# A change to a kernel

A Trainium2 kernel in raw Bass. Each change is traced through the code before it is run; then its result is given, and at the end why.

## The inputs

From the reference program:

~~~python
kernel_name = 'mk_gnn_ffn_d1_gnn_r8_6ff0ff'
~~~

The reference program's inputs, by name, type and shape:

~~~text
x: float32 [6250, 512]
src: int32 [100000]
dst: int32 [100000]
edge_attr_8: float32 [100000, 8]
L0_gnn_W: float32 [512, 512]
L0_gnn_b: float32 [512]
L0_gnn_w_att_src: float32 [8, 64]
L0_gnn_w_att_dst: float32 [8, 64]
L0_ffn_Wa: float32 [3, 160, 160]
L0_ffn_ba: float32 [3, 160]
L0_ffn_Ws: float32 [3, 160, 160]
L0_ffn_bs: float32 [3, 160]
~~~

## The kernel

This version passes the check below. Parts that the changes do not touch are left out, as marked.

~~~python
# ... lines 1 to 3 stand in the diff
from concourse import mybir
F32 = mybir.dt.float32
I32 = mybir.dt.int32
BF16 = mybir.dt.bfloat16
ALU = mybir.AluOpType
ACT = mybir.ActivationFunctionType
AX = mybir.AxisListType.X
P = 128
N, D, HEADS, E = 6250, 512, 8, 100000
HD = D // HEADS
SLOPE = 0.2
EPS = 1e-5
NODE_TILES = -(-N // P)
NODES = NODE_TILES * P
ROWS = NODES + P
NOWHERE = NODES
DC = D // P
HALF = D // 2 + HEADS // 2
ROW = 2 * HALF
GROUP = 7
GROUP_EDGES = P * GROUP
GROUPS = -(-E // GROUP_EDGES)
EDGE_TILES = GROUPS * GROUP
SLOTS = 6
EARLY_GROUPS = 2
# ... lines 29 to 37 stand in the diff
SAFE_WIDTH = 64.0
GE = 160
REM = GE - P
RESULT, CARRY_OUT = 100, 101
NIB_A, NIB_B, OP_ADD_IN, OP_SUB_IN = 0, 1, 35, 36
X_OP_ADD, X_OP_SUB = 105, 106
OPS_AT = 16
PAIRS = OPS_AT + 18
COMBOS = [(0, 0), (0, 1), (1, 0), (1, 1)]
# ... lines 47 to 52 stand in the diff
    return rows.rearrange("p (a w) -> p a w", a=2)[:, :, 0:D // 2].rearrange("p a (h d) -> p a h d", d=HD)
def row_halves(rows):
    return rows.rearrange("p (a w) -> p a w", a=2)[:, :, 0:D // 2]
def row_heads(rows):
    return rows.rearrange("p (a w) -> p a w", a=2)[:, :, D // 2:HALF]
def rows_heads(rows):
    return rows.rearrange("p k (a w) -> p k a w", a=2)[:, :, :, D // 2:HALF]
def by_half(heads):
    return heads.rearrange("p (a h) -> p a h", a=2)
def tiles_by_half(heads):
    return heads.rearrange("p k (a h) -> p k a h", a=2)
def wide(values):
# ... lines 65 to 96 left out
def gather_group(pool, t, keep, g, freed=None):
    for j in range(GROUP):
# ... lines 99 to 103 left out
        ).then_inc(keep["s_g"][g % SLOTS], 16)
def project(nc, top, banks, t, keep):
    with ExitStack() as ctx:
        def sb(name, shape, dt=F32):
            return ctx.enter_context(nc.sbuf_tensor(name, shape, dt))
# ... lines 109 to 116 stand in the diff
        w1_rest = late_slot[:, 5 * P:10 * P].rearrange("p (u m) -> p u m", m=P)
        w1_half = late_slot[:, 10 * P:25 * P].bitcast(BF16).rearrange("p (i u m) -> p i u m", i=6, m=P)
        w1_part = [w1_half[:, i, :, :] for i in range(3)]
        w1_sum = [w1_half[:, 3 + i, :, :] for i in range(2)]
        w1_pick = sb("w1_pick", [PAIRS, 3])
        eps = keep["eps"]
        bias = sb("bias", [P, D])
# ... lines 124 to 126 left out
        xT = sb("xT", [P, X, DC, P])
        less_mean = sb("less_mean", [P, X, 1])
        spare = sb("spare", [P, D])
        squares = sb("squares", [P, X, 1])
# ... lines 131 to 137 stand in the diff
        steps = sb("steps", [P, GROUPS - 1])
        over = sb("over", [P, GROUPS])
        least = sb("least", [P, GROUPS])
        spread = sb("spread", [P, SPREAD])
# ... lines 142 to 150 left out
        bases = keep["bases"]
# ... lines 152 to 155 left out
        s_part, s_zero, s_eps = sem("part_set"), sem("zeros_set"), sem("eps_set")
        s_ztab = sem("zeros_stored")
        s_x = [sem(f"x_loaded{i}") for i in range(X)]
        s_xT = [sem(f"xT_loaded{i}") for i in range(X)]
        s_out = [sem(f"hrow_stored{i}") for i in range(R)]
# ... lines 161 to 163 left out
        gathered, s_g = keep["gathered"], keep["s_g"]
        def filled(n, slots):
            return 16 * (n // slots + 1)
        with nc.Block() as block:
            @block.sync
            def _(sp):
# ... lines 170 to 179 left out
                def store_parts(b):
                    sp.wait_ge(d["split"], 5 * (b + 1))
                    rows = t["shifts"][b * BATCH * P:(b + 1) * BATCH * P, :]
# ... lines 183 to 228 left out
                for b in range(NODE_TILES // BATCH - 2, NODE_TILES // BATCH):
                    sp.wait_ge(s_ptab[b % 2], filled(b, 2))
            @block.gpsimd
            def _(pool):
# ... lines 233 to 238 stand in the diff
                        pool.wait_ge(d["esrc"], n - 1)
                        pool.wait_ge(d["edst"], n - 1)
                    pool.wait_ge(d["row"], n + 1)
# ... lines 242 to 251 left out
            def _(dve):
# ... lines 253 to 255 left out
                def scale(n):
# ... lines 257 to 264 left out
                def leaky(n):
                    dve.wait_ge(d["leak"], n + 1)
                    values = row_halves(hrow[:, n % R, :])
# ... lines 268 to 277 left out
                def split(b):
                    whole = keep["edst"][:, b * BATCH * HEADS:(b + 1) * BATCH * HEADS].rearrange("p (n h) -> p n h", h=HEADS)
                    hi, mid, lo = (parts3[:, b % 2, :, i, :] for i in range(3))
                    left = rest[:, b % 2, :, :]
                    dve.wait_ge(d["edst"], (b + 1) * BATCH)
                    if b >= 2:
                        dve.wait_ge(s_ptab[b % 2], filled(b - 2, 2))
                    nc.vector.tensor_copy(hi, whole).then_inc(d["split"], 1)
                    dve.wait_ge(d["split"], 5 * b + 1)
                    nc.vector.tensor_tensor(left, whole, hi, ALU.subtract).then_inc(d["split"], 1)
                    dve.wait_ge(d["split"], 5 * b + 2)
                    nc.vector.tensor_copy(mid, left).then_inc(d["split"], 1)
                    dve.wait_ge(d["split"], 5 * b + 3)
                    nc.vector.tensor_tensor(left, left, mid, ALU.subtract).then_inc(d["split"], 1)
                    dve.wait_ge(d["split"], 5 * b + 4)
                    nc.vector.tensor_copy(lo, left).then_inc(d["split"], 1)
                chained = 0
                def chain(ins):
                    nonlocal chained
                    chained += 1
                    ins.then_inc(d["chain"], 1)
                def after_chain():
                    dve.wait_ge(d["chain"], chained)
                def edges(step):
                    at = 2 * HEADS
# ... lines 303 to 318 left out
                    elif step == 4:
# ... lines 320 to 325 left out
                        chain(nc.vector.tensor_tensor(over[:, 0:GROUPS - 1], over[:, 0:GROUPS - 1], steps[:, :],
                                                      ALU.subtract))
                    elif step == 5:
                        after_chain()
# ... lines 330 to 335 stand in the diff
                                                      None, ALU.add))
                def highest_of(first, last):
                    return esrc[:, first:last, :, :].rearrange("p n s h -> p (s h) n")
                for c in range(DC):
                    dve.wait_ge(d["mean"], 1)
                    nc.vector.tensor_tensor(wc[:, c, :], wt[:, c, :], ps_mean[:, :], ALU.subtract).then_inc(d["wc"], 1)
# ... lines 342 to 378 left out
                chain(nc.vector.tensor_reduce(keep["general"][:, :], excess[:, :], AX, ALU.max))
# ... lines 380 to 400 left out
            def _(pe):
# ... lines 402 to 423 left out
            def _(act):
                def measure(n):
                    act.wait_ge(s_x[n % X], filled(n, X))
                    nc.scalar.activation(spare[:, :], xt[:, n % X, :], ACT.Copy, scale=-1.0 / D,
                                         accum_out=less_mean[:, n % X, :]).then_inc(d["centre"], 1)
                    act.wait_ge(d["centre"], n + 1)
                    nc.scalar.activation(spare[:, :], xt[:, n % X, :], ACT.Square, bias=less_mean[:, n % X, :],
                                         accum_out=squares[:, n % X, :]).then_inc(d["squares"], 1)
                    act.wait_ge(d["squares"], n + 1)
                    if n >= X:
                        act.wait_ge(d["rstd"], n - X + 1)
                    nc.scalar.activation(std[:, n % X, :], squares[:, n % X, :], ACT.Sqrt, bias=eps[:, 0:1],
                                         scale=1.0 / D).then_inc(d["std"], 1)
# ... lines 437 to 455 left out
def attend_any(nc, top, banks, t, keep, branch_semaphores):
    with ExitStack() as ctx:
        def sb(name, shape, dt=F32):
            return ctx.enter_context(nc.sbuf_tensor(name, shape, dt))
        def sem(name):
            branch_semaphores.append(top.enter_context(nc.semaphore(name)))
            return branch_semaphores[-1]
        before = sb("before", [P, P])
# ... lines 464 to 496 left out
        s_src, s_dst, s_dc, s_put = sem("src_idx_set"), sem("dst_idx_set"), sem("dcol_set"), sem("put_idx_set")
# ... lines 498 to 501 left out
        done = {k: sem("any_" + k) for k in names}
        chain = "same earlier n_earlier put_f score e tile_max coef".split()
        s_chain = sem("any_chain")
        s_scaled = sem("any_scaled")
        with nc.Block() as block:
# ... lines 507 to 621 left out
            def _(act):
# ... lines 623 to 626 left out
            def _(pe):
# ... lines 628 to 641 left out
def attend_windows(nc, top, psum, t, keep, branch_semaphores):
    with ExitStack() as ctx:
        def sb(name, shape, dt=F32):
            return ctx.enter_context(nc.sbuf_tensor(name, shape, dt))
        def sem(name):
            return branch_semaphores.pop() if branch_semaphores else top.enter_context(nc.semaphore(name))
# ... lines 648 to 650 left out
        Q = 3
        PARTS = 3 * HEADS
        gathered, s_g = keep["gathered"], keep["s_g"]
# ... lines 654 to 662 left out
        summed = sb("summed", [P, Q, ROW])
        carried = sb("carried", [P, GROUPS - 1])
        ident16 = sb("w_ident16", [P, P], BF16)
# ... lines 666 to 671 stand in the diff
        s_put = [sem(f"w_stored{i}") for i in range(Q)]
        s_win = [sem(f"w_window_loaded{i}") for i in range(M)]
        names = ("member member_t memberT edge_dst at_dst raised shift score leaky diff ex coef msg sums evac").split()
        d = {k: sem("w_" + k) for k in names}
# ... lines 676 to 684 left out
        def stage(g, do):
            if 0 <= g < GROUPS:
                do(g)
        with nc.Block() as block:
            @block.sync
            def _(sp):
# ... lines 691 to 697 left out
                def store(g):
                    base = base_of(g)
                    if g >= 1:
                        sp.wait_ge(s_put[(g - 1) % Q], 16 * ((g - 1) // Q + 1))
                    sp.wait_ge(d["evac"], g + 1)
                    sp.dma_start(t["agg"][bass.ds(base, P), :], summed[:, g % Q, :]).then_inc(s_put[g % Q], 16)
# ... lines 704 to 709 stand in the diff
            def _(pool):
                for g in range(EARLY_GROUPS, GROUPS):
# ... lines 712 to 714 left out
            def _(dve):
# ... lines 716 to 749 left out
                def messages(g):
# ... lines 751 to 757 left out
                    for j in range(GROUP):
                        values = row_values(gathered[:, s, j, :])
# ... lines 760 to 765 stand in the diff
                dve.wait_ge(s_no_kept, 1)
                for u in rounds(5, 0):
                    stage(u, scores)
# ... lines 769 to 774 stand in the diff
                    pe.wait_ge(d["member"], g + 1)
                    if g >= 1:
# ... lines 777 to 817 left out
            def _(act):
# ... lines 819 to 830 left out
                def evacuate(g):
                    act.wait_ge(d["sums"], GROUP * (g + 1))
# ... lines 833 to 878 stand in the diff
        subbed = sb("subbed", [P, C, 3])
        value = sb("value", [P, C, 3])
# ... lines 881 to 883 left out
        hot = sb("hot", [P, C, 2, 16])
        carry = sb("carry", [P, C])
        layer = banks[0:5]
# ... lines 887 to 899 stand in the diff
        def tiles(c):
            return min(c * C, NODE_TILES)
        def rounds(lead, drain):
            return range(-lead, ALL + drain)
# ... lines 904 to 909 stand in the diff
                def load_x(c, k):
# ... lines 911 to 923 stand in the diff
                    sp.wait_ge(d["tail"], TAIL_STEPS * (c + 1))
                    if k == C:
                        sp.dma_start(t["out"][c * C * P:(c + 1) * C * P, :].rearrange("(k p) n -> p k n", p=P),
                                     res[:, c % R, :, :]).then_inc(s_out[c % R], 16)
                    else:
# ... lines 929 to 936 stand in the diff
            @block.gpsimd
            def _(pool):
                def add_x(c, k):
# ... lines 940 to 953 stand in the diff
                    pool.wait_ge(d["choose"], done + 2)
                    nc.gpsimd.tensor_tensor(both[:, 0:k, 1], both[:, 0:k, 0], add, ALU.mult).then_inc(d["choose"], 1)
                    pool.wait_ge(d["choose"], done + 3)
                    nc.gpsimd.tensor_tensor(picks[:, c % F, 0:k, 1], both[:, 0:k, 0], both[:, 0:k, 1], ALU.subtract
                                            ).then_inc(d["choose"], 1)
                    pool.wait_ge(d["choose"], done + 4)
                    nc.gpsimd.tensor_tensor(active[:, c % F, 0:k], picks[:, c % F, 0:k, 0], picks[:, c % F, 0:k, 1],
                                            ALU.add).then_inc(d["choose"], 1)
                    pool.wait_ge(d["choose"], done + 5)
                    nc.gpsimd.tensor_tensor(active2[:, c % F, 0:k], active[:, c % F, 0:k], active[:, c % F, 0:k],
# ... lines 964 to 970 stand in the diff
                    act.wait_ge(d["mean_var"], tiles(c + 1))
                    if c >= 2:
                        act.wait_ge(d["rstd"], c - 1)
                    nc.scalar.activation(std[:, c % 2, 0:k], mean_var[:, c % 2, 0:k, 1], ACT.Sqrt, bias=eps[:, 0:1]
                                         ).then_inc(d["std"], 1)
                def normal(c, k):
                    act.wait_ge(d["affine"], 2 * (c + 1))
                    if c >= 2:
                        act.wait_ge(d["hits"], tiles(c - 1))
# ... lines 980 to 986 stand in the diff
                    act.wait_ge(d["affine"], 2 * (c + 1))
# ... lines 988 to 994 stand in the diff
                    act.wait_ge(d["feats_t"], c + 1)
                    if c >= 2:
                        act.wait_ge(d["mm1"], 5 * (c - 1))
                    nc.scalar.activation(featsT[:, c % 2, 0:k * P], feats_t[0:PAIRS, 0:k * P], ACT.Copy
                                         ).then_inc(d["featsT"], 1)
# ... lines 1000 to 1012 left out
                def keep_outs(c, k):
                    act.wait_ge(d["wide"], c + 1)
                    nc.scalar.activation(outsT[:, 0:k * P], y3[:, 0:k * P], ACT.Copy).then_inc(d["outsT"], 1)
                nc.scalar.activation(ident16[:, :], keep["ident"][:, :], ACT.Copy).then_inc(s_i16, 1)
                for c in rounds(2, 1):
# ... lines 1018 to 1027 stand in the diff
                def transpose(c, k):
                    pe.wait_ge(d["ops"], 5 * (c + 1))
                    pe.wait_ge(d["nibbles"], tiles(c + 1))
# ... lines 1031 to 1050 left out
                def layer2_tiles(c, k):
                    w = k * P
                    for g in range(4):
                        part = slice(REM * g, REM * (g + 1))
# ... lines 1055 to 1057 left out
                    for g in range(4):
                        part = slice(REM * g, REM * (g + 1))
# ... lines 1060 to 1062 left out
                def layer3_wide(c, k):
# ... lines 1064 to 1070 left out
                    nc.tensor.matmul(y3[0:32, 0:w], w3[:, 4, :], h2[:, 4, 0:w], start=False, stop=True
                                     ).then_inc(d["wide"], 1)
                def layer3_fold(c, k):
                    pe.wait_ge(d["outsT"], c + 1)
                    for j in range(k):
# ... lines 1076 to 1082 stand in the diff
                    if c < ALL:
                        layer1(c, size(c), (0, 1, 2, 3))
                    stage(c - 1, layer3_wide)
                    if c < ALL:
                        layer1(c, size(c), (4,))
                    stage(c + 1, transpose)
                    stage(c, layer2_wide)
                    stage(c - 1, layer3_fold)
                    stage(c, layer2_tiles)
            @block.vector
# ... lines 1093 to 1113 stand in the diff
                    for j in range(k):
                        nc.vector.bn_aggr(mean_var[:, c % 2, j, :], stats[:, j, :]).then_inc(d["mean_var"], 1)
                def affine(c, k):
                    dve.wait_ge(d["std"], c + 1)
                    if c >= 2:
                        dve.wait_ge(d["y"], tiles(c - 1))
                        dve.wait_ge(d["res"], tiles(c - 1))
                    nc.vector.reciprocal(rstd[:, c % 2, 0:k], std[:, c % 2, 0:k]).then_inc(d["rstd"], 1)
                    dve.wait_ge(d["rstd"], c + 1)
                    nc.vector.scalar_tensor_tensor(offset[:, c % 2, 0:k], mean_var[:, c % 2, 0:k, 0], -1.0,
# ... lines 1124 to 1169 stand in the diff
                    dve.wait_ge(d["y3"], c + 1)
                    nc.vector.tensor_tensor(v3[:, 0:k, :], y3[:, 0:8 * k].rearrange("p (k o) -> p k o", o=8),
                                            b3[:, :].unsqueeze(1).to_broadcast([P, k, 8]), ALU.add
                                            ).then_inc(d["tail"], 1)
# ... lines 1174 to 1187 left out
                    nc.vector.tensor_scalar_add(shifted[:, 0:k, :], clipped[:, 0:k, :], ROUNDER).then_inc(d["tail"], 1)
                    dve.wait_ge(d["tail"], done + 6)
                    nc.vector.tensor_scalar_add(rounded[:, 0:k, :], shifted[:, 0:k, :], -ROUNDER).then_inc(d["tail"], 1)
                    dve.wait_ge(d["tail"], done + 7)
                    dve.wait_ge(d["res"], tiles(c + 1))
# ... lines 1193 to 1198 left out
                    for j in range(k):
                        place = res[:, c % R, j, 128:160]
                        dve.wait_ge(d["hot"], tiles(c) + j + 1)
                        nc.vector.scalar_tensor_tensor(place, hot[:, j, :, :].rearrange("p a b -> p (a b)"),
                                                       active2[:, c % F, j:j + 1], place, ALU.mult, ALU.add
                                                       ).then_inc(d["placed"], 1)
# ... lines 1205 to 1221 stand in the diff
    "x": (NODES, D), "xT": (NODE_TILES, P, DC, P), "wt": (D, D), "bias": (P, D), "w_both": (P, 2, D), "ident": (P, P),
    "first_dst": (P, GROUPS),
    "src": (P, GROUPS, GROUP), "dst": (P, GROUPS, GROUP), "node_no": (P, P), "dist": (P, EDGE_TILES, HEADS), "before": (P, P),
    "w1": (PAIRS, 5, P), "w1_pick": (PAIRS, 3), "w2": (P, 13, P), "w3": (P, 5, 32), "fold": (P, 8), "b2": (P, 5), "b3": (P, 8),
    "countdown": (P, 64), "digits": (P, 2, 16),
}
def program(nc, t):
    with ExitStack() as top:
        def sb(name, shape, dt=F32):
            return top.enter_context(nc.sbuf_tensor("k_" + name, shape, dt))
        keep = {
# ... lines 1233 to 1236 left out
            "bases": sb("bases", [P, GROUPS]),
            "bases_int": sb("bases_int", [1, GROUPS], I32),
            "eps": sb("eps", [P, 1]),
# ... lines 1240 to 1242 left out
            "fold": sb("fold", [P, 8]),
            "b2": sb("b2", [P, 5]),
# ... lines 1245 to 1250 stand in the diff
            "general": sb("general", [P, 1], I32),
            "ident": top.enter_context(nc.sbuf_tensor("ident", [P, P], F32)),
            "edst": top.enter_context(nc.sbuf_tensor("edst", [P, NODE_TILES * HEADS], F32)),
        }
        psum = top.enter_context(nc.psum_tensor("bank", [P, 8, 512], F32))
        banks = [psum[:, i, :] for i in range(8)]
        t["h"] = nc.dram_tensor("table_h", (ROWS, ROW), F32).ap()
        t["agg"] = nc.dram_tensor("table_agg", (ROWS, ROW), F32).ap()
# ... lines 1259 to 1274 stand in the diff
    a["x"] = np.zeros((NODES, D), np.float32)
    a["x"][:N] = x
    a["wt"] = L0_gnn_W.T
# ... lines 1278 to 1301 left out
    for g, (net, pos) in enumerate(COMBOS):
        w, b = nets[net]
        last = slice(REM * g, REM * (g + 1))
        for part in range(3):
            rows = [(4 * part + pos, w[0][:, NIB_A]), (4 * part + 2 + pos, w[0][:, NIB_B]), (12 + part, b[0])]
            for i in range(3):
                at = OPS_AT + 6 * i + 2 * part
# ... lines 1309 to 1320 left out
        for out, row in outs:
# ... lines 1322 to 1325 left out
    a["countdown"] = np.broadcast_to(np.tile(16.0 - np.arange(16), 4).astype(np.float32), (P, 64))
# ... lines 1327 to 1335 left out
    for name, shape in SHAPES.items():
# ... lines 1337 to 1342 left out
~~~

## The check

Each version is built for the chip and then run in the instruction-level simulator with its race detector on. The run must end, and the outputs must be finite and agree with the reference within bounds. A version can fail by a data race, a semaphore race, a deadlock, NaN or inf, wrong values, a read of memory that it has not written, or a refusal by the build. The simulator fills memory that was never written with NaN and refuses most reads of bytes that still belong to an earlier tile.

## Change 1, to the kernel above

~~~diff
--- before.py
+++ after.py
@@ -1,3 +1,4 @@
+import math
 from contextlib import ExitStack
 import concourse.bass as bass
 import numpy as np
@@ -29,9 +30,13 @@
 EARLY_TILES = 40
 BATCH = 7
 DIST_PIECES = 8
-MEASURES = 5
+MEASURES = 6
+AHEAD = 2
+READY = 60
+FRONT_ROUND = 68
+FRONT_STEP = 12
 SPREAD = 2 * HEADS + MEASURES
-SPREAD_DONE = 19
+SPREAD_DONE = 20
 TINY = 1e-30
 FAR = 1 << 20
 LOWEST = -3e38
@@ -47,6 +52,8 @@
 OUTS = 6
 CHUNK = 4
 CHUNKS = NODE_TILES // CHUNK
+X_SLOTS, AGG_SLOTS, OUT_SLOTS = 4, 2, 4
+HEAD = 112
 CHOOSE_STEPS = 6
 TAIL_STEPS = 9
 def row_values(rows):
@@ -109,8 +116,7 @@
         def sem(name):
             return top.enter_context(nc.semaphore(name))
         X, R, B = 4, 6, 4
-        wt = sb("wt", [P, DC, D])
-        wc = sb("wc", [P, DC, D])
+        wt, wc = (keep["x_ahead"][:, i, :, :] for i in range(2))
         part = sb("part", [P, P])
         late_slot = keep["gathered"][0:PAIRS, SLOTS - 1, :, :].rearrange("p j w -> p (j w)")
         w1_raw = late_slot[:, 0:5 * P].rearrange("p (u m) -> p u m", m=P)
@@ -131,7 +137,7 @@
         std = sb("std", [P, X, 1])
         rstd = sb("rstd", [P, X, 1])
         hrow = sb("hrow", [P, R, ROW])
-        prod = sb("prod", [P, 2, 2, D])
+        prod = keep["agg_ahead"][:, :, 0:D].rearrange("p (s w) d -> p s w d", s=2)
         esrc = sb("esrc", [P, NODE_TILES, 2, HEADS])
         parts3 = sb("parts3", [P, 2, BATCH, 3, HEADS], BF16)
         rest = sb("parts_rest", [P, 2, BATCH, HEADS])
@@ -233,6 +239,9 @@
                 nc.gpsimd.memset(part[:, :], 1.0 / D).then_inc(s_part, 1)
                 nc.gpsimd.memset(eps[:, :], EPS).then_inc(s_eps, 1)
                 nc.gpsimd.memset(zeros[:, :], 0.0).then_inc(s_zero, 1)
+                nc.gpsimd.memset(keep["feats"][:, :, :, 12:15], 1.0).then_inc(s_zero, 1)
+                nc.gpsimd.memset(keep["feats"][:, :, :, 15:16], 0.0).then_inc(s_zero, 1)
+                pool.wait_ge(s_zero, 3)
                 pool.wait_ge(s_both, 16)
                 for n in range(NODE_TILES):
                     if n >= 2:
@@ -330,6 +339,8 @@
                         chain(nc.vector.tensor_reduce(spread[:, at + 4:at + 5], over[:, 0:GROUPS - 1], AX, ALU.max))
                         chain(nc.vector.tensor_scalar(spread[:, at:at + 1], spread[:, at:at + 1], -float(P - 1), None,
                                                       ALU.add))
+                        chain(nc.vector.tensor_scalar(spread[:, at + 5:at + 6], bases[:, READY + 1:READY + 2], -1.0,
+                                                      float(AHEAD * CHUNK * P), ALU.mult, ALU.add))
                         chain(nc.vector.tensor_scalar(spread[:, at + 1:at + 2], spread[:, at + 1:at + 2], -1.0, None,
                                                       ALU.mult))
                         chain(nc.vector.tensor_scalar(spread[:, at + 2:at + 3], spread[:, at + 2:at + 3], -float(P),
@@ -666,6 +677,12 @@
         member_t = psum[:, 4, :].bitcast(BF16)
         coef = psum[:, 6, 0:GROUP * HEADS]
         node_no = psum[:, 6, GROUP * HEADS:GROUP * HEADS + P]
+        rsum = sb("rsum_ahead", [P, CHUNK, HEADS])
+        spare = feature_spare(sb)
+        x, agg, y = keep["x_ahead"], keep["agg_ahead"], keep["y"]
+        wsum, stats, mean_var, std = keep["wsum"], keep["stats"], keep["mean_var"], keep["std"]
+        rstd, more, offset = keep["rstd"], keep["more"], keep["offset"]
+        fin = keep["d"]
         s_no_kept = sem("node_no_kept")
         s_carried, s_i16 = sem("carried_set"), sem("w_ident16_set")
         s_pool_on = sem("w_pool_went_on")
@@ -704,6 +721,18 @@
                 for u in rounds(6, 2):
                     stage(u + 6, load_window)
                     stage(u - 2, store)
+                    for c in range(AHEAD):
+                        rows = slice(c * CHUNK * P, (c + 1) * CHUNK * P)
+                        if u == 20 + c:
+                            sp.dma_start(x[:, c, :, :], t["x"][rows, :].rearrange("(k p) n -> p k n", p=P)
+                                         ).then_inc(keep["s_x"][c], 16)
+                        if u == READY + 3 + FRONT_STEP * c:
+                            if c == 0:
+                                sp.wait_ge(s_put[READY % Q], 16 * (READY // Q + 1))
+                            else:
+                                sp.wait_ge(fin["x1"], CHUNK * c)
+                            sp.dma_start(agg[:, :, :], t["agg"][rows, :].rearrange("(k p) n -> p k n", p=P)
+                                         ).then_inc(keep["s_agg"][c], 16)
                 for g in range(GROUPS - Q, GROUPS):
                     sp.wait_ge(s_put[g % Q], 16 * (g // Q + 1))
             @block.gpsimd
@@ -760,6 +789,46 @@
                         nc.vector.tensor_tensor(
                             values, values, by_half(coef[:, j * HEADS:(j + 1) * HEADS]).unsqueeze(3)
                             .to_broadcast([P, 2, HEADS // 2, HD]), ALU.mult).then_inc(d["msg"], 1)
+                def add_row(c, j):
+                    n = c * CHUNK + j
+                    if j == 0:
+                        dve.wait_ge(keep["s_agg"][c], 16)
+                        dve.wait_ge(keep["s_x"][c], 16)
+                        nc.vector.tensor_scalar_max(tiles_by_half(wsum[:, :, :]), rows_heads(agg[:, :, :]), TINY
+                                                    ).then_inc(fin["wsum"], 1)
+                        dve.wait_ge(fin["wsum"], c + 1)
+                        nc.vector.reciprocal(rsum[:, :, :], wsum[:, :, :]).then_inc(fin["rsum"], 1)
+                        dve.wait_ge(fin["rsum"], c + 1)
+                    values = row_values(agg[:, j, :])
+                    nc.vector.tensor_tensor(values, values, by_half(rsum[:, j, :]).unsqueeze(3)
+                                            .to_broadcast([P, 2, HEADS // 2, HD]), ALU.mult).then_inc(fin["scaled"], 1)
+                    dve.wait_ge(fin["scaled"], n + 1)
+                    row = x[:, c, j, :].rearrange("p (a w) -> p a w", a=2)
+                    nc.vector.tensor_tensor(row, row, row_halves(agg[:, j, :]), ALU.add).then_inc(fin["x1"], 1)
+                    dve.wait_ge(fin["x1"], n + 1)
+                    nc.vector.bn_stats(stats[:, j, :], x[:, c, j, :]).then_inc(fin["stats"], 1)
+                def measure(c):
+                    dve.wait_ge(fin["stats"], (c + 1) * CHUNK)
+                    for j in range(CHUNK):
+                        nc.vector.bn_aggr(mean_var[:, c, j, :], stats[:, j, :]).then_inc(fin["mean_var"], 1)
+                def affine(c):
+                    dve.wait_ge(fin["std"], c + 1)
+                    nc.vector.reciprocal(rstd[:, c, :], std[:, c, :]).then_inc(fin["rstd"], 1)
+                    dve.wait_ge(fin["rstd"], c + 1)
+                    nc.vector.scalar_tensor_tensor(offset[:, c, :], mean_var[:, c, :, 0], -1.0, rstd[:, c, :],
+                                                   ALU.mult, ALU.mult).then_inc(fin["affine"], 1)
+                    nc.vector.tensor_scalar_add(more[:, c, :], rstd[:, c, :], 1.0).then_inc(fin["affine"], 1)
+                def front(u):
+                    for c in range(AHEAD):
+                        step = u - FRONT_ROUND - FRONT_STEP * c
+                        if step in (0, 1, 2, 3):
+                            add_row(c, step)
+                        if step == 4:
+                            measure(c)
+                        if step == 7:
+                            affine(c)
+                        if step == 10:
+                            make_features(nc, dve, keep, spare, c, CHUNK)
                 nc.vector.tensor_copy(node_no, keep["node_no"][:, :]).then_inc(s_no_kept, 1)
                 nc.vector.scalar_tensor_tensor(carried[:, :], keep["bases"][:, 0:GROUPS - 1], keep["node_col"][:, 0:1],
                                                keep["bases"][:, 1:], ALU.add, ALU.is_equal).then_inc(s_carried, 1)
@@ -769,6 +838,7 @@
                     stage(u + 1, look_up)
                     stage(u + 5, make_member)
                     stage(u, messages)
+                    front(u)
             @block.tensor
             def _(pe):
                 def transpose(g):
@@ -833,46 +903,110 @@
                     if g >= Q:
                         act.wait_ge(s_put[g % Q], 16 * (g // Q))
                     copy(summed[:, g % Q, :].rearrange("p (a w) -> p a w", a=2), sums_of(g)).then_inc(d["evac"], 1)
+                def front(u):
+                    for c in range(AHEAD):
+                        step = u - FRONT_ROUND - FRONT_STEP * c
+                        if step == 5:
+                            act.wait_ge(fin["mean_var"], (c + 1) * CHUNK)
+                            nc.scalar.activation(std[:, c, :], mean_var[:, c, :, 1], ACT.Sqrt, bias=keep["eps"][:, 0:1]
+                                                 ).then_inc(fin["std"], 1)
+                        if step == 8:
+                            act.wait_ge(fin["affine"], 2 * (c + 1))
+                            for j in range(CHUNK):
+                                nc.scalar.activation(y[:, c, j, :], x[:, c, j, 0:HEAD], ACT.Identity,
+                                                     bias=offset[:, c, j:j + 1], scale=rstd[:, c, j:j + 1]
+                                                     ).then_inc(fin["y"], 1)
                 copy(ident16[:, :], keep["ident"][:, :]).then_inc(s_i16, 1)
                 for u in rounds(5, 2):
                     stage(u, exps)
                     stage(u - 2, evacuate)
                     stage(u + 4, turn_member)
-def finish(nc, top, banks, t, keep):
+                    front(u)
+def feature_spare(sb):
+    return {"hits": sb("hits", [P, CHUNK, 64]), "best": sb("best", [P, CHUNK, 4]), "first": sb("first", [P, CHUNK, 4]),
+            "ops_rest": sb("ops_rest", [P, CHUNK, 2])}
+def make_features(nc, dve, keep, spare, c, k):
+    y, feats, flags, countdown, d = (keep[n] for n in ("y", "feats", "flags", "countdown", "d"))
+    hits, best, first, ops_rest = (spare[n] for n in ("hits", "best", "first", "ops_rest"))
+    s = c % 2
+    dve.wait_ge(d["y"], tiles_to(c + 1))
+    if c >= 2:
+        dve.wait_ge(d["feats_t"], c - 1)
+    def ops(part):
+        return feats[:, s, 0:k, OPS_AT:].rearrange("p k (i w o) -> p k i w o", i=3, w=3)[:, :, part]
+    def spread(in_):
+        return in_.unsqueeze(2).to_broadcast([P, k, 3, 2])
+    codes = y[:, s, 0:k, X_OP_ADD:X_OP_SUB + 1]
+    nc.vector.tensor_copy(ops(0), spread(codes)).then_inc(d["ops"], 1)
+    for j in range(k):
+        nc.vector.scalar_tensor_tensor(hits[:, j, :], y[:, s, j, 16:80], 0.5, countdown[:, :],
+                                       ALU.is_gt, ALU.mult).then_inc(d["hits"], 1)
+    dve.wait_ge(d["ops"], 5 * c + 1)
+    nc.vector.tensor_tensor(ops_rest[:, 0:k, :], codes, ops(0)[:, :, 0, :], ALU.subtract
+                            ).then_inc(d["ops"], 1)
+    if c >= 2:
+        dve.wait_ge(d["choose"], CHOOSE_STEPS * (c - 1))
+    nc.vector.tensor_scalar(flags[:, c % 2, 0:k, :], y[:, s, 0:k, 0:3], 0.5, None, ALU.is_gt
+                            ).then_inc(d["flags"], 1)
+    dve.wait_ge(d["ops"], 5 * c + 2)
+    nc.vector.tensor_copy(ops(1), spread(ops_rest[:, 0:k, :])).then_inc(d["ops"], 1)
+    dve.wait_ge(d["hits"], tiles_to(c + 1))
+    nc.vector.tensor_reduce(best[:, 0:k, :], hits[:, 0:k, :].rearrange("p k (f j) -> p k f j", j=16),
+                            AX, ALU.max).then_inc(d["best"], 1)
+    dve.wait_ge(d["ops"], 5 * c + 3)
+    nc.vector.tensor_tensor(ops_rest[:, 0:k, :], ops_rest[:, 0:k, :], ops(1)[:, :, 0, :],
+                            ALU.subtract).then_inc(d["ops"], 1)
+    dve.wait_ge(d["best"], 2 * c + 1)
+    nc.vector.tensor_scalar(first[:, 0:k, :], best[:, 0:k, :], -1.0, 16.0, ALU.mult, ALU.add
+                            ).then_inc(d["best"], 1)
+    dve.wait_ge(d["ops"], 5 * c + 4)
+    nc.vector.tensor_copy(ops(2), spread(ops_rest[:, 0:k, :])).then_inc(d["ops"], 1)
+    dve.wait_ge(d["best"], 2 * c + 2)
+    for j in range(k):
+        nc.vector.scalar_tensor_tensor(
+            feats[:, s, j, 0:12].rearrange("p (w f) -> p w f", w=3),
+            best[:, j, :].unsqueeze(1).to_broadcast([P, 3, 4]), 0.0,
+            first[:, j, :].unsqueeze(1).to_broadcast([P, 3, 4]), ALU.is_gt, ALU.mult
+        ).then_inc(d["nibbles"], 1)
+def tiles_to(c):
+    return min(c * CHUNK, NODE_TILES)
+def finish(nc, banks, t, keep, done):
     with ExitStack() as ctx:
         def sb(name, shape, dt=F32):
-            return ctx.enter_context(nc.sbuf_tensor(name, shape, dt))
-        def sem(name):
-            return top.enter_context(nc.semaphore(name))
-        C, X, A, R, F = CHUNK, 4, 2, 4, 3
-        HEAD = 112
+            return ctx.enter_context(nc.sbuf_tensor(f"{name}_after_{done}", shape, dt))
+        C, X, A, R, F = CHUNK, X_SLOTS, AGG_SLOTS, OUT_SLOTS, 3
         w1, w2, w3, b2, b3 = keep["w1"], keep["w2"], keep["w3"], keep["b2"], keep["b3"]
         countdown, digits, eps, fold = keep["countdown"], keep["digits"], keep["eps"], keep["fold"]
-        x = sb("x_in", [P, X, C, D])
-        agg = sb("agg_in", [P, A, C, ROW])
-        y = sb("y", [P, 2, C, HEAD])
-        res = sb("res", [P, R, C, D])
-        wsum = sb("wsum", [P, C, HEADS])
-        stats = sb("fstats", [P, C, 6])
-        mean_var = sb("fmean_var", [P, 2, C, 2])
-        std = sb("fstd", [P, 2, C])
-        rstd = sb("frstd", [P, 2, C])
-        more = sb("more", [P, 2, C])
-        offset = sb("offset", [P, 2, C])
-        hits = sb("hits", [P, C, 64])
-        best = sb("best", [P, C, 4])
-        first = sb("first", [P, C, 4])
-        feats = sb("feats", [P, 2, C, PAIRS], BF16)
-        ops_rest = sb("ops_rest", [P, C, 2])
+        ring = keep["gathered"][:, :, :, :].rearrange("p s j w -> p (s j w)")
+        ring_at = 0
+        def from_ring(*shape):
+            nonlocal ring_at
+            size = math.prod(shape)
+            ring_at += size
+            names = "abc"[:len(shape)]
+            flat = ring[:, ring_at - size:ring_at]
+            return flat.rearrange(f"p ({' '.join(names)}) -> p {' '.join(names)}", **dict(zip(names, shape)))
+        x_late = from_ring(X - AHEAD, C, D)
+        agg = [keep["agg_ahead"], from_ring(C, ROW)]
+        y = keep["y"]
+        res = from_ring(R, C, D)
+        wsum = keep["wsum"]
+        stats = keep["stats"]
+        mean_var = keep["mean_var"]
+        std = keep["std"]
+        rstd = keep["rstd"]
+        more = keep["more"]
+        offset = keep["offset"]
+        feats = keep["feats"]
         ident16 = sb("fident16", [P, P], BF16)
-        flags = sb("flags", [P, C, 3])
+        flags = keep["flags"]
         both = sb("both", [P, C, 2])
         picks = sb("picks", [P, F, C, 2])
         active = sb("active", [P, F, C])
         active2 = sb("active2", [P, F, C])
         featsT = sb("featsT", [PAIRS, 2, C * P], BF16)
-        h1 = sb("h1", [P, 5, C * P])
-        h2 = sb("h2", [P, 5, C * P])
+        h1 = from_ring(5, C * P)
+        h2 = from_ring(5, C * P)
         outsT = sb("outsT", [P, C * P])
         v3 = sb("v3", [P, C, 8])
         added = sb("added", [P, C, 3])
@@ -887,13 +1021,10 @@
         rsum = banks[5][:, 0:C * HEADS].rearrange("p (k h) -> p k h", h=HEADS)
         feats_t = banks[6][:, :].bitcast(BF16)
         y3 = banks[7]
-        s_ones, s_i16 = sem("feats_ones_set"), sem("fin_ident16_set")
-        s_x = [sem(f"chunk_x_loaded{i}") for i in range(X)]
-        s_agg = [sem(f"chunk_agg_loaded{i}") for i in range(A)]
-        s_out = [sem(f"out_stored{i}") for i in range(R)]
-        names = ("wsum rsum scaled x1 stats mean_var std rstd affine y res ops nibbles best hits flags choose "
-                 "feats_t featsT mm1 h1 mm2 h2 wide outsT y3 tail hot placed").split()
-        d = {k: sem("fin_" + k) for k in names}
+        s_i16, s_x, s_agg, s_out, d = (keep[n] for n in ("s_i16", "s_x", "s_agg", "s_out", "d"))
+        spare = feature_spare(sb)
+        def x(c):
+            return keep["x_ahead"][:, c % X, :, :] if c % X < AHEAD else x_late[:, c % X - AHEAD, :, :]
         ALL = CHUNKS + 1
         def size(c):
             return C if c < CHUNKS else NODE_TILES - CHUNKS * C
@@ -904,6 +1035,9 @@
         def stage(c, do):
             if 0 <= c < ALL:
                 do(c, size(c))
+        def front(c, do):
+            if done <= c < ALL:
+                do(c, size(c))
         with nc.Block() as block:
             @block.sync
             def _(sp):
@@ -911,13 +1045,13 @@
                     if c >= X:
                         sp.wait_ge(d["res"], tiles(c - X + 1))
                     rows = slice(c * C * P, (c * C + k) * P)
-                    sp.dma_start(x[:, c % X, 0:k, :], t["x"][rows, :].rearrange("(k p) n -> p k n", p=P)
+                    sp.dma_start(x(c)[:, 0:k, :], t["x"][rows, :].rearrange("(k p) n -> p k n", p=P)
                                  ).then_inc(s_x[c % X], 16)
                 def load_agg(c, k):
                     if c >= A:
                         sp.wait_ge(d["x1"], tiles(c - A + 1))
                     rows = slice(c * C * P, (c * C + k) * P)
-                    sp.dma_start(agg[:, c % A, 0:k, :], t["agg"][rows, :].rearrange("(k p) n -> p k n", p=P)
+                    sp.dma_start(agg[c % A][:, 0:k, :], t["agg"][rows, :].rearrange("(k p) n -> p k n", p=P)
                                  ).then_inc(s_agg[c % A], 16)
                 def store(c, k):
                     sp.wait_ge(d["placed"], tiles(c + 1))
@@ -929,8 +1063,8 @@
                         rows = N - c * C * P
                         sp.dma_start(t["out"][N - rows:N, :], res[0:rows, c % R, 0, :]).then_inc(s_out[c % R], 16)
                 for c in rounds(4, 2):
-                    stage(c + 4, load_agg)
-                    stage(c + 4, load_x)
+                    front(c + 4, load_agg)
+                    front(c + 4, load_x)
                     stage(c - 1, store)
                 for c in range(ALL - R, ALL):
                     sp.wait_ge(s_out[c % R], 16 * (c // R + 1))
@@ -940,14 +1074,14 @@
                     pool.wait_ge(s_x[c % X], 16 * (c // X + 1))
                     for j in range(k):
                         pool.wait_ge(d["scaled"], tiles(c) + j + 1)
-                        row = x[:, c % X, j, :].rearrange("p (a w) -> p a w", a=2)
-                        nc.gpsimd.tensor_tensor(row, row, row_halves(agg[:, c % A, j, :]), ALU.add).then_inc(d["x1"], 1)
+                        row = x(c)[:, j, :].rearrange("p (a w) -> p a w", a=2)
+                        nc.gpsimd.tensor_tensor(row, row, row_halves(agg[c % A][:, j, :]), ALU.add).then_inc(d["x1"], 1)
                 def choose(c, k):
                     pool.wait_ge(d["flags"], c + 1)
                     if c >= F:
                         pool.wait_ge(d["tail"], TAIL_STEPS * (c - F + 1))
                         pool.wait_ge(d["placed"], tiles(c - F + 1))
-                    mark, add, sub = (flags[:, 0:k, i] for i in range(3))
+                    mark, add, sub = (flags[:, c % 2, 0:k, i] for i in range(3))
                     done = CHOOSE_STEPS * c
                     nc.gpsimd.tensor_tensor(picks[:, c % F, 0:k, 0], mark, add, ALU.mult).then_inc(d["choose"], 1)
                     nc.gpsimd.tensor_tensor(both[:, 0:k, 0], mark, sub, ALU.mult).then_inc(d["choose"], 1)
@@ -964,7 +1098,7 @@
                                             ALU.add).then_inc(d["choose"], 1)
                 for c in rounds(3, 0):
                     stage(c + 1, choose)
-                    stage(c + 3, add_x)
+                    front(c + 3, add_x)
             @block.scalar
             def _(act):
                 def root(c, k):
@@ -980,7 +1114,7 @@
                         act.wait_ge(d["ops"], 5 * (c - 1))
                         act.wait_ge(d["flags"], c - 1)
                     for j in range(k):
-                        nc.scalar.activation(y[:, c % 2, j, :], x[:, c % X, j, 0:HEAD], ACT.Identity,
+                        nc.scalar.activation(y[:, c % 2, j, :], x(c)[:, j, 0:HEAD], ACT.Identity,
                                              bias=offset[:, c % 2, j:j + 1], scale=rstd[:, c % 2, j:j + 1]
                                              ).then_inc(d["y"], 1)
                 def result(c, k):
@@ -988,7 +1122,7 @@
                     if c >= R:
                         act.wait_ge(s_out[c % R], 16 * (c // R))
                     for j in range(k):
-                        nc.scalar.activation(res[:, c % R, j, :], x[:, c % X, j, :], ACT.Identity,
+                        nc.scalar.activation(res[:, c % R, j, :], x(c)[:, j, :], ACT.Identity,
                                              bias=offset[:, c % 2, j:j + 1], scale=more[:, c % 2, j:j + 1]
                                              ).then_inc(d["res"], 1)
                 def features(c, k):
@@ -1018,10 +1152,10 @@
                     if 0 <= c < ALL:
                         relu1(c, size(c), (0, 1, 2, 3, 4))
                     stage(c - 1, keep_outs)
+                    stage(c + 1, features)
                     stage(c + 1, result)
-                    stage(c + 2, root)
-                    stage(c + 2, normal)
-                    stage(c + 1, features)
+                    front(c + 2, root)
+                    front(c + 2, normal)
                     stage(c, relu2)
             @block.tensor
             def _(pe):
@@ -1076,7 +1210,6 @@
                         last = nc.tensor.matmul(y3[:, 8 * j:8 * j + 8], outsT[:, j * P:(j + 1) * P], fold[:, :],
                                                 start=True, stop=True)
                     last.then_inc(d["y3"], 1)
-                pe.wait_ge(s_ones, 2)
                 pe.wait_ge(s_i16, 1)
                 stage(0, transpose)
                 for c in rounds(0, 1):
@@ -1093,21 +1226,21 @@
             def _(dve):
                 def scale(c, k):
                     dve.wait_ge(s_agg[c % A], 16 * (c // A + 1))
-                    ak = agg[:, c % A, 0:k, :]
+                    ak = agg[c % A][:, 0:k, :]
                     nc.vector.tensor_scalar_max(tiles_by_half(wsum[:, 0:k, :]), rows_heads(ak), TINY
                                                 ).then_inc(d["wsum"], 1)
                     dve.wait_ge(d["wsum"], c + 1)
                     nc.vector.reciprocal(rsum[:, 0:k, :], wsum[:, 0:k, :]).then_inc(d["rsum"], 1)
                     dve.wait_ge(d["rsum"], c + 1)
                     for j in range(k):
-                        values = row_values(agg[:, c % A, j, :])
+                        values = row_values(agg[c % A][:, j, :])
                         nc.vector.tensor_tensor(values, values, by_half(rsum[:, j, :]).unsqueeze(3)
                                                 .to_broadcast([P, 2, HEADS // 2, HD]), ALU.mult
                                                 ).then_inc(d["scaled"], 1)
                 def measure(c, k):
                     for j in range(k):
                         dve.wait_ge(d["x1"], tiles(c) + j + 1)
-                        nc.vector.bn_stats(stats[:, j, :], x[:, c % X, j, :]).then_inc(d["stats"], 1)
+                        nc.vector.bn_stats(stats[:, j, :], x(c)[:, j, :]).then_inc(d["stats"], 1)
                     dve.wait_ge(d["stats"], tiles(c + 1))
                     if c >= 2:
                         dve.wait_ge(d["std"], c - 1)
@@ -1124,46 +1257,7 @@
                                                    rstd[:, c % 2, 0:k], ALU.mult, ALU.mult).then_inc(d["affine"], 1)
                     nc.vector.tensor_scalar_add(more[:, c % 2, 0:k], rstd[:, c % 2, 0:k], 1.0).then_inc(d["affine"], 1)
                 def features(c, k):
-                    s = c % 2
-                    dve.wait_ge(d["y"], tiles(c + 1))
-                    if c >= 2:
-                        dve.wait_ge(d["feats_t"], c - 1)
-                    def ops(part):
-                        return feats[:, s, 0:k, OPS_AT:].rearrange("p k (i w o) -> p k i w o", i=3, w=3)[:, :, part]
-                    def spread(in_):
-                        return in_.unsqueeze(2).to_broadcast([P, k, 3, 2])
-                    codes = y[:, s, 0:k, X_OP_ADD:X_OP_SUB + 1]
-                    nc.vector.tensor_copy(ops(0), spread(codes)).then_inc(d["ops"], 1)
-                    for j in range(k):
-                        nc.vector.scalar_tensor_tensor(hits[:, j, :], y[:, s, j, 16:80], 0.5, countdown[:, :],
-                                                       ALU.is_gt, ALU.mult).then_inc(d["hits"], 1)
-                    dve.wait_ge(d["ops"], 5 * c + 1)
-                    nc.vector.tensor_tensor(ops_rest[:, 0:k, :], codes, ops(0)[:, :, 0, :], ALU.subtract
-                                            ).then_inc(d["ops"], 1)
-                    if c >= 1:
-                        dve.wait_ge(d["choose"], CHOOSE_STEPS * c)
-                    nc.vector.tensor_scalar(flags[:, 0:k, :], y[:, s, 0:k, 0:3], 0.5, None, ALU.is_gt
-                                            ).then_inc(d["flags"], 1)
-                    dve.wait_ge(d["ops"], 5 * c + 2)
-                    nc.vector.tensor_copy(ops(1), spread(ops_rest[:, 0:k, :])).then_inc(d["ops"], 1)
-                    dve.wait_ge(d["hits"], tiles(c + 1))
-                    nc.vector.tensor_reduce(best[:, 0:k, :], hits[:, 0:k, :].rearrange("p k (f j) -> p k f j", j=16),
-                                            AX, ALU.max).then_inc(d["best"], 1)
-                    dve.wait_ge(d["ops"], 5 * c + 3)
-                    nc.vector.tensor_tensor(ops_rest[:, 0:k, :], ops_rest[:, 0:k, :], ops(1)[:, :, 0, :],
-                                            ALU.subtract).then_inc(d["ops"], 1)
-                    dve.wait_ge(d["best"], 2 * c + 1)
-                    nc.vector.tensor_scalar(first[:, 0:k, :], best[:, 0:k, :], -1.0, 16.0, ALU.mult, ALU.add
-                                            ).then_inc(d["best"], 1)
-                    dve.wait_ge(d["ops"], 5 * c + 4)
-                    nc.vector.tensor_copy(ops(2), spread(ops_rest[:, 0:k, :])).then_inc(d["ops"], 1)
-                    dve.wait_ge(d["best"], 2 * c + 2)
-                    for j in range(k):
-                        nc.vector.scalar_tensor_tensor(
-                            feats[:, s, j, 0:12].rearrange("p (w f) -> p w f", w=3),
-                            best[:, j, :].unsqueeze(1).to_broadcast([P, 3, 4]), 0.0,
-                            first[:, j, :].unsqueeze(1).to_broadcast([P, 3, 4]), ALU.is_gt, ALU.mult
-                        ).then_inc(d["nibbles"], 1)
+                    make_features(nc, dve, keep, spare, c, k)
                 def tail(c, k):
                     done = TAIL_STEPS * c
                     dve.wait_ge(d["choose"], CHOOSE_STEPS * (c + 1))
@@ -1205,17 +1299,15 @@
                     dve.wait_ge(d["tail"], done + 8)
                     nc.vector.tensor_tensor(res[:, c % R, 0:k, 160], res[:, c % R, 0:k, 160], carry[:, 0:k], ALU.add
                                             ).then_inc(d["tail"], 1)
-                nc.vector.memset(feats[:, :, :, 12:15], 1.0).then_inc(s_ones, 1)
-                nc.vector.memset(feats[:, :, :, 15:16], 0.0).then_inc(s_ones, 1)
                 for c in rounds(3, 2):
-                    stage(c + 1, features)
-                    stage(c + 2, measure)
+                    front(c + 1, features)
+                    front(c + 2, measure)
                     if c < 0:
-                        stage(c + 2, affine)
-                        stage(c + 3, scale)
+                        front(c + 2, affine)
+                        front(c + 3, scale)
                     else:
-                        stage(c + 3, scale)
-                        stage(c + 2, affine)
+                        front(c + 3, scale)
+                        front(c + 2, affine)
                     stage(c - 1, tail)
 ROUNDER = 1.5 * 2.0 ** 23
 SHAPES = {
@@ -1245,6 +1337,18 @@
             "b3": sb("b3", [P, 8]),
             "countdown": sb("countdown", [P, 64]),
             "digits": sb("digits", [P, 2, 16]),
+            "x_ahead": sb("x_ahead", [P, AHEAD, CHUNK, D]),
+            "agg_ahead": sb("agg_ahead", [P, CHUNK, ROW]),
+            "y": sb("y", [P, 2, CHUNK, HEAD]),
+            "wsum": sb("wsum", [P, CHUNK, HEADS]),
+            "stats": sb("fstats", [P, CHUNK, 6]),
+            "mean_var": sb("fmean_var", [P, 2, CHUNK, 2]),
+            "std": sb("fstd", [P, 2, CHUNK]),
+            "rstd": sb("frstd", [P, 2, CHUNK]),
+            "more": sb("more", [P, 2, CHUNK]),
+            "offset": sb("offset", [P, 2, CHUNK]),
+            "feats": sb("feats", [P, 2, CHUNK, PAIRS], BF16),
+            "flags": sb("flags", [P, 2, CHUNK, 3]),
             "reach": sb("reach", [P, 2 * HEADS]),
             "node_no": sb("node_no", [P, P]),
             "node_col": sb("node_col", [P, 1]),
@@ -1259,16 +1363,25 @@
         t["maxima"] = nc.dram_tensor("table_maxima", (ROWS, 2 * HEADS), F32).ap()
         t["shifts"] = nc.dram_tensor("table_shifts", (ROWS, 3 * HEADS), BF16).ap()
         keep["s_g"] = [top.enter_context(nc.semaphore(f"gathered{i}")) for i in range(SLOTS)]
+        def sem(name):
+            return top.enter_context(nc.semaphore(name))
+        keep["s_i16"] = sem("fin_ident16_set")
+        keep["s_x"] = [sem(f"chunk_x_loaded{i}") for i in range(X_SLOTS)]
+        keep["s_agg"] = [sem(f"chunk_agg_loaded{i}") for i in range(AGG_SLOTS)]
+        keep["s_out"] = [sem(f"out_stored{i}") for i in range(OUT_SLOTS)]
+        names = ("wsum rsum scaled x1 stats mean_var std rstd affine y res ops nibbles best hits flags choose "
+                 "feats_t featsT mm1 h1 mm2 h2 wide outsT y3 tail hot placed").split()
+        keep["d"] = {k: sem("fin_" + k) for k in names}
         branch_semaphores = []
-        with nc.sbuf_tensor("gathered", [P, SLOTS, GROUP, ROW], F32) as gathered:
-            keep["gathered"] = gathered
-            project(nc, top, banks, t, keep)
-            _, (general,) = nc.values_load_multi_w_load_instructions(keep["general"][0:1, 0:1], min_val=0, max_val=1)
-            with nc.If(general):
-                attend_any(nc, top, banks, t, keep, branch_semaphores)
-            with nc.Else():
-                attend_windows(nc, top, psum, t, keep, branch_semaphores)
-        finish(nc, top, banks, t, keep)
+        keep["gathered"] = top.enter_context(nc.sbuf_tensor("gathered", [P, SLOTS, GROUP, ROW], F32))
+        project(nc, top, banks, t, keep)
+        _, (general,) = nc.values_load_multi_w_load_instructions(keep["general"][0:1, 0:1], min_val=0, max_val=1)
+        with nc.If(general):
+            attend_any(nc, top, banks, t, keep, branch_semaphores)
+            finish(nc, banks, t, keep, 0)
+        with nc.Else():
+            attend_windows(nc, top, psum, t, keep, branch_semaphores)
+            finish(nc, banks, t, keep, AHEAD)
 def layout(x, src, dst, edge_attr_8, L0_gnn_W, L0_gnn_b, L0_gnn_w_att_src, L0_gnn_w_att_dst,
            L0_ffn_Wa, L0_ffn_ba, L0_ffn_Ws, L0_ffn_bs):
     a = {}
~~~

### Trace

1. Hunks in order.
- Constants: `MEASURES` 6, `SPREAD_DONE` 20, `AHEAD` 2, `READY` 60, `FRONT_ROUND` 68, `FRONT_STEP` 12.
- `project`: `wt`, `wc` alias `x_ahead`; `prod` aliases `agg_ahead`; Pool sets the `feats` constants on `s_zero`; one more `spread` column.
- `attend_windows`: SP loads x and agg for chunks 0 and 1; DVE gets `add_row`, `measure`, `affine` and features; ACT gets root and `y`.
- `make_features` is factored out; `flags` gets two slots.
- `finish(nc, banks, t, keep, done)`: big buffers come from `gathered`; front stages skip c < `done`; ACT `features` moves before `result`; the `s_ones` wait goes.
- `program`: new keep tensors, hoisted semaphores, `gathered` kept throughout, `finish` called in both branches.

2. Aliases in `project`. `x_ahead` is [128,2,4,512]; each half is [P,4,512], the old `wt` shape as DC = CHUNK = 4. `agg_ahead[:, :, 0:D]` is four rows of 512 with pitch 520, split to [P,2,2,512]. A view merging w with d would be illegal, but the uses of `prod` are left out. The windows code overwrites these bytes only in a later Block, so the old contents are dead.

3. `s_zero` now reaches 3. Could a wait at 1 be met by the wrong memset? `zeros` is the first of the three in Pool's queue, and the skill calls GpSimd's queue strict FIFO, per Q7. An instruction completes when all eight cores signal, so the first increment is that of `zeros`. Pool then waits for 3, so `feats[...,12:16]` is written before the Block ends. The features write 0:12 and 16:34, thus all 34 columns are defined, and the dropped `pe.wait_ge(s_ones, 2)` has its replacement there.

4. The new measure. `at` = 16, `at+5` = 21, SPREAD = 22. GROUPS = ceil(100000/896) = 112, so `bases[:, 61:62]` is in range. The value is 1024 − base_61; for dst sorted evenly, base_61 is near 3416, so it is negative. One extra `chain` moves 19 to 20, agreeing with `SPREAD_DONE`. The comparison forming `excess` is left out; the neighbouring measures have the same "positive is bad" form (maximum step minus 128).

5. Are agg rows 0..1023 final when loaded? At u=63 SP first runs `store(61)`, which waits for store 60 by `s_put[(g - 1) % Q]`. The explicit wait is `s_put[0] >= 16*(20+1)` = 336; groups 0,3,...,60 are 21 stores, and store 63 is not yet issued. Each store waited for the one before. Stores 61 onward begin at base_61 ≥ 1024 by the measure, so they touch no loaded row. The carry rule passes a row on only where base_g + column equals the next base, so rows below base_61 receive nothing later.

6. Second load, u=75: `sp.wait_ge(fin["x1"], 4)`. The x1 add is the last reader of each agg row, and head reads precede it through `wsum`/`rsum`. Overwriting `agg_ahead` is ordered. x loads at u=20, 21 give `s_x[0]`, `s_x[1]` 16 each.

7. Deadlock in the windows loop?
- DVE runs c=0 adds at u=68..71, `bn_aggr` at 72, affine at 75, features at 78.
- ACT runs root at 73 and y at 76.
- ACT 73 needs DVE 72; DVE 75 needs ACT 73; ACT 76 needs DVE 75; DVE 78 needs ACT 76. Every edge points to an earlier round.
- SP at 75 waits for DVE 71, whose windows were requested by SP earlier. Evacuation 77, which needs store 74, is ACT's round 79.
- c=1 is 12 later, ending at u=90 of 111. No cycle.

8. Data order within the front. Scaled row n waits `scaled >= n+1`; the add waits `x1 >= n+1` before `bn_stats`; `bn_aggr` waits `stats >= 4(c+1)`. `rstd` is waited for before `offset` and `more`. ACT y waits `affine >= 2(c+1)`, which follows x1 on DVE. Does `bn_stats` of c=1 overwrite `stats` under c=0's `bn_aggr`? Both are DVE, eight rounds apart, and DVE waited for `std >= 1`, which needs `mean_var >= 4`; ordered.

9. Features. `hits` for c+1 is written after DVE waited `best >= 2c+1`. `flags` slot c%2 at c=2 waits `choose >= 6`, all of choose(0); in general 6(c−1) is choose(c−2). Pool reads `flags[:, c % 2, ...]` after `flags >= c+1`. The weaker wait matches two slots.

10. Handover with done=2. Windows leave wsum 2, rsum 2, scaled 8, x1 8, stats 8, mean_var 8, std 2, rstd 2, affine 4, y 8, ops 10, best 4, hits 8, flags 2, nibbles 8. In `finish`, c=2: load_agg waits x1 ≥ 4, then `s_agg[0]` becomes 32 = 16*(2//2+1). c=3 gives `s_agg[1]` 32. `s_x[2]` expects 16 and c=4 in slot 0 expects 32 after res ≥ 4, from `result(0)`, which still runs through `stage`. `scale(2)` waits wsum ≥ 3; `affine(2)` waits std ≥ 3. Counts agree. Chunk 12 has one tile and uses slot 0.

11. ACT reorder: could `features(c+1)` ahead of `result(c+1)`, `root(c+2)` block? It needs PE `transpose(c+1)`, which needs DVE features(c+1), the first item of DVE round c, which needs y(c+1) from ACT round c−1. PE round c reaches the transpose after layer1 parts, fed by featsT(c) of ACT round c−1 and h2 of c−1. DVE affine(c+2) follows and waits on root(c+2) later in ACT round c; nothing before root needs affine(c+2). With done=0, c=−1: ACT features(0) waits on DVE features(0), fed by normal(0) at c=−2. No cycle. Pool choose(c+1) needs tail(c−2), from DVE round c−1.

12. Ring space: x_late 4096, agg 2080, res 8192, h1 2560, h2 2560 sum to 19488 words of 6*7*520 = 21840. Pieces are disjoint. `size` inside `from_ring` and `done` inside `choose`/`tail` are local, so `front` sees the argument. The two finish calls use distinct names by suffix, and no semaphore is created twice.

13. SBUF: keep grows by about 29 KiB; `project` loses 24 KiB. In the branches `gathered` is 87,360 B as before. Other branch buffers are partly left out, so no total can be formed. New Pool operands are SBUF only; DVE reads at most one PSUM tensor. `countdown` and `eps` are kept tensors: `eps` is set in `project`; the load of `countdown` is left out, though `finish` holds none.

14. Finding: no fault in the printed lines. The riskiest access is the early read of `t["agg"]` under continuing stores, closed by `sp.wait_ge(s_put[READY % Q], 16 * (READY // Q + 1))` with the new spread measure. Residual risk is in hidden lines: `prod` views, space, and the `excess` test. The forecast is a pass.

Verdict before the run: it passes the check (chance of passing: 80 in 100).

### Result

The version passed the check. It also gave the right result on a Trainium2 chip.

## Why change 1 passed

A near version read memory that it had not written, or went out of bounds:

~~~text
RuntimeError: Attempt to read data for sbuf tensor gathered_on (id: 119) accessed memory that's potentially conflicting with
  - gathered (line 1367, 
~~~

From that version to this one (the hunks that bear on the fault; 2 others are left out):

~~~diff
--- before.py
+++ after.py
@@ -977,8 +978,17 @@
         w1, w2, w3, b2, b3 = keep["w1"], keep["w2"], keep["w3"], keep["b2"], keep["b3"]
         countdown, digits, eps, fold = keep["countdown"], keep["digits"], keep["eps"], keep["fold"]
-        x_late = sb("x_late", [P, X - AHEAD, C, D])
-        agg = [keep["agg_ahead"], sb("agg_late", [P, C, ROW])]
+        ring = keep["gathered"][:, :, :, :].rearrange("p s j w -> p (s j w)")
+        ring_at = 0
+        def from_ring(*shape):
+            nonlocal ring_at
+            size = math.prod(shape)
+            ring_at += size
+            names = "abc"[:len(shape)]
+            flat = ring[:, ring_at - size:ring_at]
+            return flat.rearrange(f"p ({' '.join(names)}) -> p {' '.join(names)}", **dict(zip(names, shape)))
+        x_late = from_ring(X - AHEAD, C, D)
+        agg = [keep["agg_ahead"], from_ring(C, ROW)]
         y = keep["y"]
-        res = sb("res", [P, R, C, D])
+        res = from_ring(R, C, D)
         wsum = keep["wsum"]
         stats = keep["stats"]
@@ -1364,16 +1374,12 @@
         keep["d"] = {k: sem("fin_" + k) for k in names}
         branch_semaphores = []
-        with ExitStack() as ring:
-            keep["gathered"] = ring.enter_context(nc.sbuf_tensor("gathered", [P, SLOTS, GROUP, ROW], F32))
-            project(nc, top, banks, t, keep)
+        keep["gathered"] = top.enter_context(nc.sbuf_tensor("gathered", [P, SLOTS, GROUP, ROW], F32))
+        project(nc, top, banks, t, keep)
         _, (general,) = nc.values_load_multi_w_load_instructions(keep["general"][0:1, 0:1], min_val=0, max_val=1)
         with nc.If(general):
-            with nc.sbuf_tensor("gathered_any", [P, SLOTS, GROUP, ROW], F32):
-                attend_any(nc, top, banks, t, keep, branch_semaphores)
+            attend_any(nc, top, banks, t, keep, branch_semaphores)
             finish(nc, banks, t, keep, 0)
         with nc.Else():
-            with nc.sbuf_tensor("gathered_on", [P, SLOTS, GROUP, ROW], F32) as gathered:
-                keep["gathered"] = gathered
-                attend_windows(nc, top, psum, t, keep, branch_semaphores)
+            attend_windows(nc, top, psum, t, keep, branch_semaphores)
             finish(nc, banks, t, keep, AHEAD)
 def layout(x, src, dst, edge_attr_8, L0_gnn_W, L0_gnn_b, L0_gnn_w_att_src, L0_gnn_w_att_dst,
~~~

The change could most easily have broken at the ownership of the gather buffer. Pool in the windows branch starts at `for g in range(EARLY_GROUPS, GROUPS)`, so groups 0 and 1 must already have been gathered in `project`, and `messages` reads them from `gathered`. The line that keeps this right is `keep["gathered"] = top.enter_context(...)`: one tensor held through `project`, both branches and `finish`.

The near version closed `gathered` after `project` and opened `gathered_on` for the windows branch. Its message names a read through `gathered_on` of bytes conflicting with `gathered`. Likely those are the two early groups, since the message names no instruction. The deciding rule comes from the check: most reads of bytes that still belong to an earlier tile are refused.

Holding the ring would leave `finish` less space, so `from_ring` carves its large buffers out of the same tensor: 19488 of 21840 words. SP reuses those bytes after `sp.wait_ge(s_put[g % Q], 16 * (g // Q + 1))` for the last stores; each store waits on `evac`, and each evacuation on `sums`. The matmul operands are left out, so that these end the last ring reads is likely.

The early `agg` load holds by `sp.wait_ge(s_put[READY % Q], 16 * (READY // Q + 1))`, 336 at READY = 60, with the new spread measure.

The trace in hindsight. The forecast was right. Steps 5, 7 and 10 decided it: 21 stores give 336, the front's last feature round is 90 of 111, and the handover counts agree with `done` = 2. Step 12 recounts to 19488 of 21840 words, but it tested only that the pieces are disjoint, not which tensor owns the ring's bytes after `project`; the near version broke there. Steps 2, 4 and 13 rested partly on left-out lines (uses of `prod`, the `excess` test, the space total). The pass settles, for the tested input, that the build finds space and the views of `prod` are accepted. The `general` branch followed by `finish` with 0 is likely not run.

To carry over. When a buffer filled early in one phase is read in a later one, check that both phases hold the same allocation under one scope, since the check refuses most reads, through a new tensor, of bytes that still belong to the old one. When later buffers are carved out of it, check the wait that ends its last reads.
